# A change to a kernel

A Trainium2 kernel in raw Bass. Each change is traced through the code before it is run; then its result is given, and at the end why.

## The inputs

From the reference program:

~~~python
kernel_name = 'mk_prb_d1_jaxref_r4_f2f730'
~~~

The reference program's inputs, by name, type and shape:

~~~text
L0_attn_x: float32 [16, 512, 256]
L0_attn_Wq: float32 [256, 256]
L0_attn_Wk: float32 [256, 256]
L0_attn_Wv: float32 [256, 256]
L0_attn_Wo: float32 [256, 256]
L0_ffn_router_w: float32 [32, 256]
L0_ffn_router_bias: float32 [32]
L0_ffn_gate_w: float32 [32, 128, 256]
L0_ffn_up_w: float32 [32, 128, 256]
L0_ffn_down_w: float32 [32, 256, 128]
L0_ffn_sgate_w: float32 [512, 256]
L0_ffn_sup_w: float32 [512, 256]
L0_ffn_sdown_w: float32 [256, 512]
~~~

## The kernel

This version passes the check below. Parts that the changes do not touch are left out, as marked.

~~~python
from contextlib import ExitStack
import numpy as np
import concourse.bass as bass
from concourse import mybir
F32 = mybir.dt.float32
BF16 = mybir.dt.bfloat16
I32 = mybir.dt.int32
U32 = mybir.dt.uint32
ALU = mybir.AluOpType
ACT = mybir.ActivationFunctionType
AX = mybir.AxisListType
P = 128
BATCH, SEQ, D = 16, 512, 256
NT = SEQ // P
KC = D // P
NH, DH = 16, 16
NG, GH = 4, 4
E, TOPK, HE, HS = 32, 4, 128, 512
NM = HS // P
TOKENS = BATCH * SEQ
NPART = 3
Q_PART = [0, 0, 0, 1, 1, 2]
K_PART = [0, 1, 2, 0, 1, 0]
NSTACK = len(Q_PART)
KROWS = NSTACK * DH
MROWS = KROWS + NPART
# ... lines 27 to 35 left out
MAX_UNITS = [(0, 0, 4, 4), (1, 0, 4, 2), (2, 0, 2, 1), (2, 2, 2, 1), (3, 0, 2, 1), (3, 2, 2, 1)]
NU1 = len(MAX_UNITS)
NU2 = GH + 1
# ... lines 39 to 108 stand in the diff
    table = nc.dram_tensor("table", (TABLE, 2), I32, kind="Internal").ap()
    y_dram = nc.dram_tensor("y_dram", (TOKENS * TOPK, D), F32, kind="Internal").ap()
    ctx = ExitStack()
    with ctx:
        def sb(name, shape, dt=F32, where=None):
            return (where or ctx).enter_context(nc.sbuf_tensor(name, shape, dt))
        def sem(name):
            return ctx.enter_context(nc.semaphore(name))
# ... lines 117 to 119 left out
        counts = sb("counts", [P, E])
        ps_g = [ctx.enter_context(nc.psum_tensor(f"ps_g{i}", [P, 512], F32)) for i in range(3)]
        ps_u = [ctx.enter_context(nc.psum_tensor(f"ps_u{i}", [P, 2, 512], F32)) for i in range(2)]
# ... lines 123 to 127 left out
def phase_a(nc, sb_, sem, ident, identb, iota_e, counts, ps_g, ps_u, ps_av, x, wqkvr, wo, wgu_s, wd_s, bias,
            rope_cos, rope_sin, values, sum_dram, table):
    stack = ExitStack()
    with stack:
# ... lines 132 to 136 left out
        w_d = sb("w_d", [P, NM, D])
# ... lines 138 to 142 left out
        before = sb("before", [P, P], BF16)
# ... lines 144 to 151 left out
        xn = sb("xn", [P, NT, D])
        xn_t = sb("xn_t", [P, KC, SEQ])
# ... lines 154 to 158 left out
        q_t = sb("q_t", [P, NPART, KC, SEQ], BF16)
        k_t = sb("k_t", [P, NPART, KC, SEQ], BF16)
        v_new = sb("v_new", [P, NT, D])
        logits = sb("logits", [P, NT, E])
        q_st = sb("q_st", [P, NH, SEQ], BF16)
# ... lines 164 to 168 left out
        neg_t = sb("neg_t", [NPART * GH, 2, SEQ], BF16)
        probs = [sb(f"probs{i}", [P, NU2, 1024]) for i in range(2)]
        av = sb("av", [P, SEQ])
        rden = sb("rden", [P, NT, GH])
        attn = sb("attn", [P, NT, D])
        attn_t = sb("attn_t", [P, KC, SEQ])
        th = sb("th", [P, 2, SEQ])
        gth = sb("gth", [P, SEQ])
        hid = sb("hid", [P, NM, SEQ])
# ... lines 178 to 192 left out
        slotf = sb("slotf", [P, NT * TOPK])
        slot = sb("slot", [P, NT * TOPK], I32)
        dest_f = sb("dest_f", [P, NT * TOPK])
        entry = sb("entry", [P, NT * TOPK, 2], I32)
# ... lines 197 to 203 stand in the diff
        scattered = sem("scattered")
        xn_ready, parts_ready, v_placed = sem("xn_ready"), sem("parts_ready"), sem("v_placed")
        v_ready = sem("v_ready")
        passed_pool, passed_dve, passed_sp = sem("passed_pool"), sem("passed_dve"), sem("passed_sp")
        neg_parts, tanh_done, av_out, exps, chosen_ready = \
            sem("neg_parts"), sem("tanh_done"), sem("av_out"), sem("exps"), sem("chosen_ready")
        pe = {n: sem("pe_" + n) for n in ("xT", "qk", "vr", "qT", "kT", "gate", "up", "s1", "negT", "s2", "av", "avT",
                                          "aT", "sum", "rank")}
        dve_front, dve_chain, pool_chain, ex_ready, rope1 = \
            sem("dve_front"), sem("dve_chain"), sem("pool_chain"), sem("ex_ready"), sem("rope1")
        STACK_DMAS = NSTACK * 2
        SCATTERS = 2 * 16 * NT * TOPK
        def done(name, b, k):
            return b * TIMES[name] + k + 1
# ... lines 218 to 234 stand in the diff
            def link(self, b, ins, apart=False):
                ins.then_inc(self.s, 1)
                self.k = self.k % self.per + 1
                self.eng.wait_ge(self.s, b * self.per + self.k)
                if apart:
                    hold(self.eng, self.passed)
            def closed(self):
                assert self.k == self.per, (self.k, self.per)
        @block.sync
        def _(sp):
            sp.dma_start(w_qkvr[:, :, :], wqkvr.rearrange("(c p) n -> p c n", p=P)).then_inc(weights, 16)
            sp.dma_start(cos[:, :, :], rope_cos.rearrange("(t p) c -> p t c", p=P)).then_inc(weights, 16)
            sp.dma_start(sin[:, :, :], rope_sin.rearrange("(t p) c -> p t c", p=P)).then_inc(weights, 16)
            sp.dma_start(bias_bc[:, :], bias.partition_broadcast(P)).then_inc(weights, 16)
            sp.dma_start(w_gu[:, :, :], wgu_s.rearrange("(c p) n -> p c n", p=P)).then_inc(weights, 16)
            sp.dma_start(w_d[:, :, :], wd_s.rearrange("(c p) n -> p c n", p=P)).then_inc(weights, 16)
            sp.dma_start(w_o[:, :, :], wo.rearrange("(c p) n -> p c n", p=P)).then_inc(weights, 16)
            def tokens(dram, b):
                return dram[bass.ds(b * SEQ, SEQ), :].rearrange("(t p) d -> p t d", p=P)
            def stack_rows(nb, step, env):
                sp.wait_ge(S["q_t"], done("q_t", nb, NT - 1))
                sp.wait_ge(S["k_t"], done("k_t", nb, NT - 1))
                for c in range(KC):
                    if not env[3]:
                        sp.wait_ge(pe["s2"], nb * NG * NU2 - (KC - 1 - c) * 2 * NU2)
                    for dst, src, which in ((q_st, q_t, Q_PART), (k_st, k_t, K_PART)):
                        for s in range(NSTACK):
                            sp.dma_start(dst[DH * s:DH * (s + 1), 8 * c:8 * c + 8, :],
                                         src[:, which[s], c, :]
                                         ).then_inc(stacked[c], 16)
# ... lines 265 to 271 stand in the diff
                    if env[0].get((("xT", 0), 0)):
                        x_load(b + 1)
# ... lines 274 to 282 stand in the diff
                    sp.dma_start(tokens(sum_dram, b), osum[:, :, :]).then_inc(sum_out, 16)
            sp.dma_start(xin[:, :, :], tokens(x, 0)).then_inc(x_in, 16)
            sp.wait_ge(inited, 1)
# ... lines 286 to 292 stand in the diff
            blank = probs[0][:, :, :].rearrange("p u n -> p (u n)")[:, 0:2 * TABLE // P].bitcast(I32)
            chain = Chain(pool, pool_chain, 4 * NT, passed_pool)
            made = [0]
# ... lines 296 to 327 left out
            def qkv(nb, step, env):
                t = step[1]
                pool.wait_ge(S["rope"], done("rope", nb, t))
                chain.link(nb, pool.tensor_tensor(rqk[:], rp1[:, t % 2, :], rp2[:, t % 2, :], ALU.add))
                if not (env[3] and t < 2):
                    pool.wait_ge(pe["kT"], NT * nb + t - 1)
                hold(pool, passed_pool)
                chain.link(nb, pool.tensor_copy(parts[:, t % 2, 0, :], rqk[:]))
                pool.wait_ge(parts_ready, NT * nb + t)
                chain.link(nb, pool.tensor_tensor(rres[:], rqk[:], parts[:, t % 2, 0, :], ALU.subtract), apart=True)
                chain.link(nb, pool.tensor_copy(parts[:, t % 2, 1, :], rres[:]))
                pool.tensor_tensor(parts[:, t % 2, 2, :], rres[:], parts[:, t % 2, 1, :],
                                   ALU.subtract).then_inc(parts_ready, 1)
# ... lines 341 to 363 stand in the diff
            def xT(nb, step, env):
                t, bank = step[1], env[0][step, 0][0]
                act.wait_ge(pe["xT"], NT * nb + t + 1)
                if t == 0 and not env[3]:
                    act.wait_ge(pe["up"], NM * nb)
                nc.scalar.activation(xn_t[:, :, t * P:(t + 1) * P],
# ... lines 370 to 376 stand in the diff
                    if not env[3]:
                        act.wait_ge(chosen_ready, nb)
                nc.scalar.activation(v_new[:, t, :], ps_g[bank][:, 0:D], ACT.Copy).then_inc(v_ready, 1)
                nc.scalar.activation(logits[:, t, :], ps_g[bank][:, D:D + E], ACT.Copy).then_inc(S["logits"], 1)
            def partsT(nb, step, env):
                t = step[1]
                for k, (dst, p_, n) in enumerate(((q_t, "qT", "q_t"), (k_t, "kT", "k_t"))):
                    bank = env[0][step, k][0]
                    act.wait_ge(pe[p_], NT * nb + t + 1)
                    if t == 0 and k == 0:
                        for c in range(KC):
                            act.wait_ge(stacked[c], 16 * STACK_DMAS * nb)
                    nc.scalar.activation(
# ... lines 390 to 396 stand in the diff
                    act.wait_ge(S["hidden"], done("hidden", b, m - 2))
                else:
# ... lines 399 to 415 stand in the diff
                _, g, u = step
                act.wait_ge(pe["s2"], NG * NU2 * b + NU2 * g + u + 1)
                if u == 0:
                    act.wait_ge(pe["av"], NG * b + (g - 1 if g >= 2 else 0))
                nc.scalar.activation(probs[g % 2][:, u, :], ps_u[env[1][step][0]][:, :, :].rearrange("p a n -> p (a n)"),
                                     ACT.Exp, scale=SCALE).then_inc(S["probs"], 1)
            def out_av(b, step, env):
                g = step[1]
                act.wait_ge(pe["av"], NG * b + g + 1)
                act.wait_ge(pe["avT"], NG * b + g)
                nc.scalar.activation(av[:, :], ps_av[:, :], ACT.Copy).then_inc(av_out, 1)
            def aT(b, step, env):
                p_, bank = step[1], env[0][step, 0][0]
                act.wait_ge(pe["aT"], 2 * b + p_ + 1)
                act.wait_ge(pe["sum"], 2 * b)
# ... lines 431 to 447 stand in the diff
                    ins = nc.vector.bn_stats(stats[:, t, :], xin[:, t, :])
                front.link(nb, ins, apart=True)
                for t in range(NT):
# ... lines 451 to 468 stand in the diff
                                            ALU.mult).then_inc(xn_ready, 1)
            def qkv(nb, step, env):
                t, bank = step[1], env[0][step, 0][0]
                dve.wait_ge(pe["qk"], NT * nb + t + 1)
                if not (env[3] and t < 2):
                    dve.wait_ge(parts_ready, NT * nb + t - 1)
                def halves(a):
                    return a.rearrange("p (g s c) -> p g s c", g=2 * KC, s=2)
                nc.vector.tensor_tensor(rp1[:, t % 2, :].rearrange("p (g c) -> p g c", c=P),
                                        ps_g[bank][:, :].rearrange("p (g c) -> p g c", c=P),
                                        cos[:, t:t + 1, :].broadcast_to([P, 2 * KC, P]), ALU.mult).then_inc(rope1, 1)
                nc.vector.tensor_tensor(halves(rp2[:, t % 2, :]), halves(ps_g[bank][:, :])[:, :, ::-1, :],
                                        sin[:, t:t + 1, :].rearrange("p o (s c) -> p o s c", s=2
                                                                     ).broadcast_to([P, 2 * KC, 2, P // 2]), ALU.mult
# ... lines 483 to 497 stand in the diff
                i, h0, nh, per_bank = MAX_UNITS[u]
                ps = ps_u[env[1][step][0]]
                n = (i + 1) * P
                if u == 0:
                    dve.wait_ge(neg_parts, NG * b + max(0, g - 1))
                dve.wait_ge(pe["s1"], NG * NU1 * b + NU1 * g + u + 1)
# ... lines 504 to 507 left out
                nc.vector.tensor_reduce(neg[:, g % 2, i, h0:h0 + nh], src, AX.X, ALU.max, negate=True
                                        ).then_inc(S["row_max"], 1)
            def negsplit(b, step, env):
# ... lines 511 to 520 left out
            def avT(b, step, env):
                g, bank = step[1], env[0][step, 0][0]
                ps = ps_g[bank][:, :].rearrange("p (t h c) -> p t h c", t=NT, c=2 * DH)
                dve.wait_ge(pe["avT"], NG * b + g + 1)
                dve.wait_ge(pe["aT"], 2 * b)
                dve.wait_ge(S["attn"], NG * b + g)
                back.link(b, nc.vector.reciprocal(rden[:], ps[:, :, :, DH]))
                nc.vector.tensor_tensor(
                    attn[:, :, g * GH * DH:(g + 1) * GH * DH].rearrange("p t (h c) -> p t h c", c=DH),
# ... lines 530 to 536 stand in the diff
                    dve.wait_ge(sum_out, 16 * b)
                nc.vector.tensor_tensor(osum[:, 2 * p_:2 * p_ + 2, :],
                                        ps_u[u][:, p_, :].rearrange("p (t n) -> p t n", t=2),
                                        xres[:, 2 * p_:2 * p_ + 2, :], ALU.add).then_inc(S["sums"], 1)
            def route(b, step, env):
                dve.wait_ge(S["logits"], done("logits", b, NT - 1))
                dve.wait_ge(exps, b)
# ... lines 544 to 546 left out
                    ins = nc.vector.max(top_v[:, t, :], lg[:, t, :])
                back.link(b, ins, apart=True)
                for t in range(NT):
# ... lines 550 to 556 stand in the diff
                    top_f[:].rearrange("p t (j o) -> p (t j) o", o=1).broadcast_to([P, NT * TOPK, E]), ALU.is_equal))
                dve.wait_ge(pe["rank"], b)
                with nc.allow_low_precision(reason="zeros and ones are exact"):
                    nc.vector.tensor_reduce(chosen[:], onehot[:].rearrange("p t j e -> p t e j"), AX.X, ALU.add
                                            ).then_inc(chosen_ready, 1)
                top1 = top_v[:, :, 0:1]
# ... lines 563 to 572 stand in the diff
                def bc(a):
                    return a.rearrange("p (t o) -> p t o", o=1).broadcast_to([P, NT, TOPK])
                back.link(b, nc.vector.tensor_tensor(pr4[:], exo[:, :, E:E + TOPK], bc(zs[:, 1, :]), ALU.mult))
                back.link(b, nc.vector.tensor_reduce(zs[:, 2, :], pr4[:], AX.X, ALU.add))
                back.link(b, nc.vector.tensor_scalar(zs[:, 2, :], zs[:, 2, :], 1e-12, None, ALU.max))
# ... lines 578 to 588 stand in the diff
                back.link(b, ins)
                back.link(b, nc.vector.tensor_reduce(slotf[:], onehot[:].rearrange("p t j e -> p (t j) e"), AX.X,
# ... lines 591 to 602 stand in the diff
            def bank_of(step, k, env):
# ... lines 604 to 627 stand in the diff
                ps = bank_of(step, 0, env)
                pe_.wait_ge(xn_ready, NT * nb + t + 1)
# ... lines 630 to 644 stand in the diff
                for k, name in enumerate(("qT", "kT")):
                    ps = bank_of(step, k, env)[:, :].bitcast(BF16)
                    for a in range(NPART * KC):
                        lo = D * k + P * (a % KC)
# ... lines 649 to 663 stand in the diff
                ps = unit_of(step, env)
                if u == 0 and g % 2 == 0:
                    pe_.wait_ge(stacked[g // 2], 16 * STACK_DMAS * (b + 1))
# ... lines 667 to 676 left out
                ins.then_inc(pe["s1"], 1)
            def negT(b, step, env):
                g = step[1]
                ps = bank_of(step, 0, env)[:, :].bitcast(BF16)
                pe_.wait_ge(neg_parts, NG * b + g + 1)
                for t in range(NT):
                    ins = nc.tensor.transpose(ps[0:NPART * GH, t * P:(t + 1) * P],
                                              neg_p[:, g % 2, t, :, :].rearrange("p a h -> p (a h)"), identb[:])
                ins.then_inc(pe["negT"], 1)
            def s2(b, step, env):
# ... lines 687 to 693 stand in the diff
                else:
                    pieces = [(j // 2, (j % 2) * 2 * P, 2, GH * g + j) for j in range(GH)]
                    masks = [(0, 2 * P, 2), (1, 2 * P, 2)]
# ... lines 697 to 711 left out
            def av_(b, step, env):
# ... lines 713 to 718 left out
                for kt in range(NT):
                    n = SEQ - kt * P
                    for j in range(GH):
                        if kt == 2:
                            rhs = pr[:, GH, j * 2 * P:j * 2 * P + n]
                        else:
                            lo = {0: 0, 1: SEQ, 3: SEQ + 3 * P}[kt]
                            rhs = pr[:, j, lo:lo + n]
                        ins = nc.tensor.matmul(ps_av[2 * DH * j:2 * DH * (j + 1), kt * P:SEQ],
                                               v_pad[:, kt, GH * g + j, :], rhs, start=(kt == 0), stop=(kt == NT - 1),
                                               skip_group_check=True)
                ins.then_inc(pe["av"], 1)
            def avT(b, step, env):
                g = step[1]
                ps = bank_of(step, 0, env)
                pe_.wait_ge(av_out, NG * b + g + 1)
                for t in range(NT):
                    ins = nc.tensor.transpose(ps[:, t * P:(t + 1) * P], av[:, t * P:(t + 1) * P], ident[:])
                ins.then_inc(pe["avT"], 1)
            def aT(b, step, env):
                p_ = step[1]
                ps = bank_of(step, 0, env)
                pe_.wait_ge(S["attn"], done("attn", b, NG - 1))
                for t in range(2):
                    for c in range(KC):
                        lo = (t * KC + c) * P
# ... lines 745 to 760 stand in the diff
                        ins = nc.tensor.matmul(ps[:, p_, (t % 2) * D:(t % 2 + 1) * D], attn_t[:, c, t * P:(t + 1) * P],
                                               w_o[:, c, :], start=False, stop=(c == KC - 1), skip_group_check=True)
                ins.then_inc(pe["sum"], 1)
            def rank(b, step, env):
                ps = bank_of(step, 0, env)
                pe_.wait_ge(chosen_ready, b + 1)
                ch = chosen[:].rearrange("p t e -> p (t e)")
                nc.tensor.matmul(ps[:, 0:NT * E], before[:], ch, start=True, stop=False, skip_group_check=True)
                for k in range(1, NT):
                    nc.tensor.matmul(ps[:, k * E:NT * E], ones[:], ch[:, 0:(NT - k) * E], start=False, stop=False,
                                     skip_group_check=True)
                for k in range(NT):
                    ins = nc.tensor.matmul(ps[:, NT * E:(NT + 1) * E], ones[:], ch[:, k * E:(k + 1) * E], start=False,
                                           stop=(k == NT - 1), skip_group_check=True)
# ... lines 775 to 781 stand in the diff
    stack = ExitStack()
    with stack:
# ... lines 784 to 786 left out
        w_d = sb("we_d", [P, E, D])
# ... lines 788 to 814 left out
        ws, plan, plan_pe, ready = sem("ws"), sem("plan"), sem("plan_pe"), sem("ready")
# ... lines 816 to 838 left out
        def _(sp):
            sp.wait_ge(filled, 16 * E)
            sp.wait_ge(ready, 1)
            def stage(n, k, first):
                if k % 4:
                    return
                _, places = nc.values_load_multi_w_load_instructions(
# ... lines 846 to 1000 left out
            def link(ins):
                n_[0] += 1
                ins.then_inc(dchain, 1)
                dve.wait_ge(dchain, n_[0])
# ... lines 1005 to 1064 left out
    stack = ExitStack()
# ... lines 1066 to 1147 left out
~~~

## The check

Each version is built for the chip and then run in the instruction-level simulator with its race detector on. The run must end, and the outputs must be finite and agree with the reference within bounds. A version can fail by a data race, a semaphore race, a deadlock, NaN or inf, wrong values, a read of memory that it has not written, or a refusal by the build. The simulator fills memory that was never written with NaN and refuses most reads of bytes that still belong to an earlier tile.

## Change 1, to the kernel above

~~~diff
--- before.py
+++ after.py
@@ -39,70 +39,55 @@
 def hold(eng, passed):
     eng.sem_inc(passed, 1)
 def attention_steps(with_next):
-    s = [("ffn", 0), ("ffn", 1)]
-    s += [("s1", 0, 0), ("s1", 0, 1), ("route",), ("s1", 0, 2), ("ffn", 2), ("s1", 0, 3), ("s1", 0, 4), ("s1", 0, 5),
-          ("negsplit", 0)]
-    s += [("ffn", 3), ("negT", 0), ("s1", 1, 0), ("s1", 1, 1), ("rank",)]
-    if with_next:
-        s += [("ln",)]
-    nxt = {1: [], 2: [], 3: [], 4: []}
-    if with_next:
-        nxt = {1: [("xT", 0), ("xT", 1), ("xT", 2), ("xT", 3)],
-               2: [("qkv", 0), ("qkv", 1)], 3: [("partsT", 0), ("qkv", 2)],
-               4: [("partsT", 1), ("qkv", 3)]}
+    def nxt(*steps):
+        return list(steps) if with_next else []
+    s = [("route",), ("gate", 0), ("s1", 0, 0), ("up", 0), ("s1", 0, 1), ("gate", 1), ("exps",), ("s1", 0, 2), ("up", 1),
+         ("s1", 0, 3), ("rankA",), ("gate", 2), ("s1", 0, 4), ("up", 2), ("s1", 0, 5), ("negsplit", 0)]
+    fill = {
+        1: [[("up", 3), ("rank",), ("rankB",)], [("copy",)] + nxt(("lnA",)), nxt(("lnB",)) + [("rankC",)], [("scat", 0)] + nxt(("lnC",)),
+            nxt(("xT", 0), ("xT", 1), ("xT", 2), ("xT", 3)), nxt(("qk", 0)), nxt(("vr", 0))],
+        2: [[("av", 0)], nxt(("qk", 1)), [("avT", 0)] + nxt(("vr", 1)), [("scat", 1)], nxt(("qk", 2)), nxt(("vr", 2)),
+            nxt(("partsT", 0))],
+        3: [[("av", 1)], nxt(("qk", 3)), [("avT", 1)] + nxt(("vr", 3)), [], nxt(("partsT", 1)), [],
+            nxt(("partsT", 2))],
+    }
     for g in range(1, NG):
-        if g > 1:
-            s += [("s1", g, 0), ("negT", g - 1), ("s1", g, 1)]
-        fill = list(nxt[g])
+        f = fill[g]
+        if g == 1:
+            s += [("gate", 3)]
+        s += [("negT", g - 1), ("s1", g, 0)] + f[0] + [("s1", g, 1)] + f[1]
         for u in range(2, NU1):
-            s += [("s1", g, u)]
-            if u == 3 and fill:
-                s += [fill.pop(0)]
-            s += [("s2", g - 1, u - 2)]
-            if u == 2 and g > 1:
-                s += [("av", g - 2)]
-            if u == 4 and fill:
-                s += [fill.pop(0)]
-            if u == 4 and g > 1:
-                s += [("avT", g - 2)]
-        s += [("negsplit", g), ("s2", g - 1, 4)] + fill
-    s += nxt[4][:1]
-    s += [("negT", NG - 1), ("av", NG - 2)] + nxt[4][1:] + [("s2", NG - 1, 0), ("s2", NG - 1, 1), ("avT", NG - 2),
-          ("s2", NG - 1, 2), ("s2", NG - 1, 3), ("s2", NG - 1, 4)]
-    if with_next:
-        s += [("partsT", 2)]
-    s += [("av", NG - 1), ("down",)]
-    if with_next:
-        s += [("partsT", 3), ("stack",)]
-    s += [("avT", NG - 1), ("aT", 0), ("aT", 1), ("oproj", 0), ("oproj", 1)]
+            s += [("s1", g, u), ("s2", g - 1, u - 2)] + f[u]
+        s += [("negsplit", g), ("s2", g - 1, 4)] + f[6]
+    s += [("negT", 3), ("av", 2)] + nxt(("partsT", 3), ("stack",)) + [("scat", 2), ("scat", 3), ("s2", 3, 0), ("s2", 3, 1),
+          ("avT", 2), ("s2", 3, 2), ("s2", 3, 3), ("s2", 3, 4), ("down", 0), ("down", 1), ("av", 3), ("down", 2),
+          ("avT", 3), ("down", 3), ("aT", 0), ("aT", 1), ("oproj", 0), ("oproj", 1)]
     return s
-FIRST_STEPS = [("ln",)] + [("xT", t) for t in range(NT)] + [("qkv", 0), ("qkv", 1)] + \
-    [("partsT", 0), ("qkv", 2), ("partsT", 1), ("qkv", 3), ("partsT", 2), ("partsT", 3), ("stack",)]
-BANKS_OF = {"ffn": ("hidden", "hidden"), "negT": ("neg_t",), "avT": ("attn",), "xT": ("xn_t",), "qkv": ("rope", "logits"),
-            "partsT": ("q_t", "k_t"), "aT": ("attn_t",), "rank": ("slots",)}
-NEXT_STEPS = ("ln", "xT", "qkv", "partsT", "stack")
+FIRST_STEPS = [("lnA",), ("lnB",), ("lnC",)] + [("xT", t) for t in range(NT)] + \
+    [("qk", 0), ("vr", 0), ("qk", 1), ("vr", 1), ("partsT", 0), ("qk", 2), ("vr", 2), ("partsT", 1), ("qk", 3),
+     ("vr", 3), ("partsT", 2), ("partsT", 3), ("stack",)]
+BANKS_OF = {"gate": ("hidden",), "up": ("hidden",), "negT": ("neg_t",), "avT": ("attn",), "xT": ("xn_t",), "qk": ("rope",),
+            "vr": ("logits",), "partsT": ("q_t", "k_t"), "aT": ("attn_t",), "rank": ("ranked",)}
+NEXT_STEPS = ("lnA", "lnB", "lnC", "xT", "qk", "vr", "partsT", "stack")
 TIMES = {"hidden": NM, "neg_t": NG, "attn": NG, "xn_t": NT, "rope": NT, "logits": NT, "q_t": NT, "k_t": NT,
-         "attn_t": 2, "slots": 1, "row_max": NG * NU1, "probs": NG * NU2, "sums": 2}
-def bank_plan(steps, nbanks=3):
-    plan, last, seen, n = {}, [None] * nbanks, {}, 0
+         "attn_t": 2, "ranked": 1, "row_max": NG * NU1, "probs": NG * NU2, "sums": 2}
+def plans(steps, last_banks, last_units):
+    banks, units, last_banks, last_units = {}, {}, list(last_banks), list(last_units)
+    nb = nu = 0
     for step in steps:
+        idx, ahead = step[1] if len(step) > 1 else 0, int(step[0] in NEXT_STEPS)
         for k, name in enumerate(BANKS_OF.get(step[0], ())):
-            b = n % nbanks
-            n += 1
-            plan[step, k] = (b, last[b])
-            idx = step[1] if len(step) > 1 else 0
-            last[b] = (name, idx, step[0] in NEXT_STEPS)
-    return plan
-def unit_plan(steps):
-    plan, last, n = {}, [None, None], 0
-    for step in steps:
-        if step[0] in ("s1", "s2", "down"):
-            u = n % 2
-            n += 1
-            plan[step] = (u, last[u])
-            last[u] = {"s1": lambda: ("row_max", step[1] * NU1 + step[2]), "s2": lambda: ("probs", step[1] * NU2 + step[2]),
-                       "down": lambda: ("sums", 1)}[step[0]]()
-    return plan
+            banks[step, k] = (nb, last_banks[nb])
+            last_banks[nb] = (name, idx, ahead)
+            nb = (nb + 1) % len(last_banks)
+        if step[0] in ("s1", "s2") or step == ("down", 0):
+            units[step] = (nu, last_units[nu])
+            last_units[nu] = {"s1": ("row_max", idx * NU1 + step[-1], 0), "s2": ("probs", idx * NU2 + step[-1], 0),
+                              "down": ("sums", 1, 0)}[step[0]]
+            nu = (nu + 1) % len(last_units)
+    return banks, units, last_banks, last_units
+def one_later(last):
+    return [u and (u[0], u[1], u[2] - 1) for u in last]
 def block_kernel(nc, x, wqkvr, wo, wgu_s, wd_s, bias, wgu_e, wd_e, rope_cos, rope_sin, out):
     values = nc.dram_tensor("values", (E * REGION, D), F32, kind="Internal").ap()
     sum_dram = nc.dram_tensor("sum_dram", (TOKENS, D), F32, kind="Internal").ap()
@@ -197,7 +182,7 @@
         xs = sb("xs", [P, NT, D])
         S = {n: sem(n) for n in TIMES}
         consts, weights, inited, table_set = sem("consts"), sem("weights"), sem("inited"), sem("table_set")
-        copied = sem("copied")
+        xs_ready, slots = sem("xs_ready"), sem("slots")
         x_in, x_res, sum_out = sem("x_in"), sem("x_res"), sem("sum_out")
         stacked = [sem("stacked0"), sem("stacked1")]
         neg_rows = [sem("neg_rows0"), sem("neg_rows1")]
@@ -218,17 +203,19 @@
         block = stack.enter_context(nc.Block())
         body = attention_steps(True)
         tail = attention_steps(False)
-        def run(eng, handlers, per=None):
-            def steps(order, b, nb, first):
-                bp, up = bank_plan(order), unit_plan(order)
+        def run(eng, handlers):
+            def steps(order, b, nb, first, last_banks, last_units):
+                bp, up, lb, lu = plans(order, last_banks, last_units)
                 for step in order:
                     if step[0] in handlers:
                         handlers[step[0]](nb if step[0] in NEXT_STEPS else b, step, (bp, up, b, first))
-            steps(FIRST_STEPS, 0, 0, True)
-            steps(body, 0, 1, False)
+                return lb, lu
+            lb, lu = steps(FIRST_STEPS, 0, 0, True, [None] * 3, [None] * 2)
+            lb, lu = steps(body, 0, 1, False, one_later(lb), lu)
+            lb, lu = one_later(lb), one_later(lu)
             with eng.Fori(1, BATCH - 1) as b:
-                steps(body, b, b + 1, False)
-            steps(tail, BATCH - 1, None, False)
+                assert (lb, lu) == tuple(map(one_later, steps(body, b, b + 1, False, lb, lu)))
+            steps(tail, BATCH - 1, None, False, lb, lu)
         class Chain:
             def __init__(self, eng, s, per, passed):
                 self.eng, self.s, self.per, self.passed, self.k = eng, s, per, passed, 0
@@ -265,7 +252,7 @@
             def x_load(nb):
                 sp.wait_ge(xn_ready, NT * nb)
                 sp.dma_start(xin[:, :, :], tokens(x, nb)).then_inc(x_in, 16)
-            def ffn(b, step, env):
+            def gate(b, step, env):
                 if step[1] == 0:
                     sp.wait_ge(S["sums"], 2 * b)
                     sp.dma_start(xres[:, :, :], tokens(x, b)).then_inc(x_res, 16)
@@ -274,9 +261,8 @@
             def neg_store(b, step, env):
                 g = step[1]
                 sp.wait_ge(S["neg_t"], done("neg_t", b, g))
-                for p_ in range(NPART):
-                    sp.dma_start(q_st[KROWS + p_:KROWS + p_ + 1, GH * g:GH * g + GH, :],
-                                 neg_t[GH * p_:GH * p_ + GH, g % 2, :]).then_inc(neg_rows[g % 2], 16)
+                sp.dma_start(q_st[KROWS:MROWS, GH * g:GH * g + GH, :],
+                             neg_t[:, g % 2, :]).then_inc(neg_rows[g % 2], 16)
             def store(b, step, env):
                 if step[1] == 1:
                     sp.wait_ge(S["sums"], 2 * b + 2)
@@ -286,7 +272,7 @@
             sp.dma_start(table.rearrange("(p r) c -> p (r c)", p=P),
                          probs[0][:, :, :].rearrange("p u n -> p (u n)")[:, 0:2 * TABLE // P].bitcast(I32)
                          ).then_inc(table_set, 16)
-            run(sp, {"stack": stack_rows, "ffn": ffn, "negT": neg_store, "oproj": store})
+            run(sp, {"stack": stack_rows, "gate": gate, "negT": neg_store, "oproj": store})
             sp.wait_ge(sum_out, 16 * BATCH)
         @block.gpsimd
         def _(pool):
@@ -341,23 +327,24 @@
                 if t == NT - 1:
                     chain.closed()
             def place_v(b, step, env):
-                if step[1] == 1:
+                if step[1] == 0:
                     pool.wait_ge(v_ready, NT * (b + 1))
                     pool.wait_ge(pe["av"], NG * b)
                     hold(pool, passed_pool)
                     pool.tensor_copy(v_pad[:, :, :, 0:DH], v_new[:].rearrange("p t (h r) -> p t h r", r=DH)
                                      ).then_inc(v_placed, 1)
             def scatter(b, step, env):
-                pool.wait_ge(copied, b + 1)
-                pool.wait_ge(S["slots"], b + 1)
+                t = step[1]
+                pool.wait_ge(xs_ready, NT * b + NT)
+                pool.wait_ge(slots, b + 1)
                 hold(pool, passed_pool)
-                for k in range(NT * TOPK):
+                for k in range(TOPK * t, TOPK * (t + 1)):
                     pool.indirect_dma_start(table[:, :], bass.IndirectOffsetOnAxis(ap=slot[:, k:k + 1], axis=0),
                                             entry[:, k, :], None).then_inc(scattered, 16)
                     pool.indirect_dma_start(values[:, :], bass.IndirectOffsetOnAxis(ap=slot[:, k:k + 1], axis=0),
                                             xs[:, k // TOPK, :], None).then_inc(scattered, 16)
             pool.wait_ge(table_set, 16)
-            run(pool, {"qkv": qkv, "ffn": place_v, "rank": scatter})
+            run(pool, {"qk": qkv, "up": place_v, "scat": scatter})
             pool.wait_ge(scattered, SCATTERS * BATCH)
         @block.scalar
         def _(act):
@@ -370,7 +357,7 @@
                                      ps_g[bank][:, 0:D].rearrange("p (c n) -> p c n", c=KC), ACT.Copy
                                      ).then_inc(S["xn_t"], 1)
             def qkv(nb, step, env):
-                t, bank = step[1], env[0][step, 1][0]
+                t, bank = step[1], env[0][step, 0][0]
                 act.wait_ge(pe["vr"], NT * nb + t + 1)
                 if t == 0:
                     act.wait_ge(v_placed, nb)
@@ -390,7 +377,7 @@
                         dst[:, :, :, t * P:(t + 1) * P].rearrange("p a c n -> p (a c) n"),
                         ps_g[bank][:, :].bitcast(BF16)[:, 0:NPART * D].rearrange("p (a n) -> p a n", n=P), ACT.Copy
                     ).then_inc(S[n], 1)
-            def ffn(b, step, env):
+            def gate(b, step, env):
                 m = step[1]
                 act.wait_ge(pe["gate"], NM * b + m + 1)
                 if m >= 2:
@@ -399,17 +386,18 @@
                     act.wait_ge(S["hidden"], NM * b)
                 nc.scalar.activation(th[:, m % 2, :], ps_g[env[0][step, 0][0]][:, :], ACT.Tanh, scale=0.5
                                      ).then_inc(tanh_done, 1)
-                if m == 0:
-                    act.wait_ge(xn_ready, NT * (b + 1))
-                    act.wait_ge(scattered, SCATTERS * b)
-                    nc.scalar.activation(xs[:], xn[:], ACT.Copy).then_inc(copied, 1)
+            def copy(b, step, env):
+                act.wait_ge(xn_ready, NT * (b + 1))
+                act.wait_ge(scattered, SCATTERS * b)
+                for t in range(NT):
+                    nc.scalar.activation(xs[:, t, :], xn[:, t, :], ACT.Copy).then_inc(xs_ready, 1)
             def negT(b, step, env):
                 g, bank = step[1], env[0][step, 0][0]
                 act.wait_ge(pe["negT"], NG * b + g + 1)
                 if g >= 2:
-                    act.wait_ge(neg_rows[g % 2], 16 * NPART * (2 * b + g // 2))
+                    act.wait_ge(neg_rows[g % 2], 16 * (2 * b + g // 2))
                 else:
-                    act.wait_ge(neg_rows[g % 2], 16 * NPART * 2 * b)
+                    act.wait_ge(neg_rows[g % 2], 16 * 2 * b)
                 nc.scalar.activation(neg_t[:, g % 2, :], ps_g[bank][:, :].bitcast(BF16)[0:NPART * GH, 0:SEQ],
                                      ACT.Copy).then_inc(S["neg_t"], 1)
             def s2(b, step, env):
@@ -431,17 +419,17 @@
                 nc.scalar.activation(
                     attn_t[:, :, 2 * p_ * P:2 * (p_ + 1) * P].rearrange("p c (t n) -> p t c n", t=2),
                     ps_g[bank][:, :].rearrange("p (t c n) -> p t c n", t=2, c=KC), ACT.Copy).then_inc(S["attn_t"], 1)
-            def rank(b, step, env):
+            def exponentials(b, step, env):
                 act.wait_ge(ex_ready, b + 1)
                 nc.scalar.activation(exo[:, :, :], ex[:, :, :], ACT.Exp).then_inc(exps, 1)
             act.wait_ge(table_set, 16)
-            run(act, {"xT": xT, "qkv": qkv, "partsT": partsT, "ffn": ffn, "negT": negT, "s2": s2, "av": out_av, "aT": aT,
-                      "rank": rank})
+            run(act, {"xT": xT, "vr": qkv, "partsT": partsT, "gate": gate, "copy": copy, "negT": negT, "s2": s2,
+                      "av": out_av, "aT": aT, "exps": exponentials})
         @block.vector
         def _(dve):
-            front = Chain(dve, dve_front, 2 + 3 + 3 * 4, passed_dve)
-            back = Chain(dve, dve_chain, NM + 3 * NG + NG + 6 + 13, passed_dve)
-            def ln(nb, step, env):
+            front = Chain(dve, dve_front, 2 + 3 + 3 * 3, passed_dve)
+            back = Chain(dve, dve_chain, NM + 3 * NG + NG + 6 + 12, passed_dve)
+            def ln_a(nb, step, env):
                 dve.wait_ge(x_in, 16 * (nb + 1))
                 dve.wait_ge(xn_ready, NT * nb)
                 for t in range(NT):
@@ -451,18 +439,20 @@
                     ins = nc.vector.bn_aggr(mv[:, t, :], stats[:, t, :])
                 front.link(nb, ins)
                 front.link(nb, nc.vector.tensor_scalar(ve[:], mv[:, :, 1], EPS, None, ALU.add))
+            def ln_b(nb, step, env):
                 front.link(nb, nc.vector.tensor_scalar(rs_t[:].bitcast(I32), ve[:].bitcast(I32), 1, None,
                                                        ALU.arith_shift_right))
                 front.link(nb, nc.vector.tensor_scalar(rs[:].bitcast(I32), rs_t[:].bitcast(I32), -1.0, MAGIC,
                                                        ALU.mult, ALU.add))
-                for _ in range(4):
+                for _ in range(3):
                     front.link(nb, nc.vector.scalar_tensor_tensor(out=rs_t[:], in0=rs[:], scalar=-0.5, in1=rs[:],
                                                                   op0=ALU.mult, op1=ALU.mult))
                     front.link(nb, nc.vector.tensor_tensor(rs_t[:], rs_t[:], ve[:], ALU.mult))
                     front.link(nb, nc.vector.scalar_tensor_tensor(out=rs[:], in0=rs_t[:], scalar=1.5, in1=rs[:],
                                                                   op0=ALU.add, op1=ALU.mult))
                 front.closed()
-                dve.wait_ge(copied, nb)
+            def ln_c(nb, step, env):
+                dve.wait_ge(xs_ready, NT * nb)
                 dve.wait_ge(pe["xT"], NT * nb)
                 for t in range(NT):
                     nc.vector.tensor_scalar(xn[:, t, :], xin[:, t, :], mv[:, t, 0:1], rs[:, t:t + 1], ALU.subtract,
@@ -483,15 +473,16 @@
                                         ).then_inc(S["rope"], 1)
             def ffn(b, step, env):
                 m = step[1]
+                (g_bank, _), (u_bank, _) = env[0][("gate", m), 0], env[0][step, 0]
                 dve.wait_ge(tanh_done, NM * b + m + 1)
                 dve.wait_ge(S["hidden"], NM * b + m)
                 back.link(b, nc.vector.scalar_tensor_tensor(out=gth[:], in0=th[:, m % 2, :], scalar=1.0,
-                                                            in1=ps_g[env[0][step, 0][0]][:, :], op0=ALU.add,
+                                                            in1=ps_g[g_bank][:, :], op0=ALU.add,
                                                             op1=ALU.mult))
                 dve.wait_ge(pe["up"], NM * b + m + 1)
                 dve.wait_ge(pe["sum"], 2 * b)
                 nc.vector.scalar_tensor_tensor(out=hid[:, m, :], in0=gth[:], scalar=0.5,
-                                               in1=ps_g[env[0][step, 1][0]][:, :], op0=ALU.mult, op1=ALU.mult
+                                               in1=ps_g[u_bank][:, :], op0=ALU.mult, op1=ALU.mult
                                                ).then_inc(S["hidden"], 1)
             def s1(b, step, env):
                 _, g, u = step
@@ -530,7 +521,7 @@
                     ps[:, :, :, 0:DH], rden[:].rearrange("p t (h o) -> p t h o", o=1).broadcast_to([P, NT, GH, DH]),
                     ALU.mult).then_inc(S["attn"], 1)
             def oproj(b, step, env):
-                p_, u = step[1], env[1][("down",)][0]
+                p_, u = step[1], env[1][("down", 0)][0]
                 dve.wait_ge(pe["sum"], 2 * b + p_ + 1)
                 if p_ == 0:
                     dve.wait_ge(x_res, 16 * (b + 1))
@@ -550,7 +541,6 @@
                     ins = nc.vector.max_index(top_i[:, t, :], top_v[:, t, :], lg[:, t, :])
                 back.link(b, ins)
                 back.link(b, nc.vector.tensor_copy(top_f[:], top_i[:, :, 0:TOPK]))
-                dve.wait_ge(scattered, SCATTERS * b)
                 back.link(b, nc.vector.tensor_tensor(
                     onehot[:].rearrange("p t j e -> p (t j) e"),
                     iota_e[:].rearrange("p (o e) -> p o e", o=1).broadcast_to([P, NT * TOPK, E]),
@@ -563,10 +553,10 @@
                 nc.vector.tensor_tensor(ex[:, :, 0:E], lg[:], top1.broadcast_to([P, NT, E]), ALU.subtract)
                 nc.vector.tensor_tensor(ex[:, :, E:E + TOPK], top_v[:, :, 0:TOPK],
                                         top1.broadcast_to([P, NT, TOPK]), ALU.subtract).then_inc(ex_ready, 1)
+                dve.wait_ge(S["ranked"], b)
                 back.link(b, nc.vector.tensor_tensor(base[:], counts[:], region[:], ALU.add))
-            def rank(b, step, env):
-                bank = env[0][step, 0][0]
-                dve.wait_ge(S["slots"], b)
+            def rank_a(b, step, env):
+                dve.wait_ge(scattered, SCATTERS * b)
                 dve.wait_ge(exps, b + 1)
                 back.link(b, nc.vector.tensor_reduce(zs[:, 0, :], exo[:, :, 0:E], AX.X, ALU.add))
                 back.link(b, nc.vector.reciprocal(zs[:, 1, :], zs[:, 0, :]))
@@ -578,11 +568,16 @@
                 back.link(b, nc.vector.reciprocal(zs[:, 3, :], zs[:, 2, :]))
                 back.link(b, nc.vector.tensor_tensor(
                     entry[:, :, 1].bitcast(F32).rearrange("p (t j) -> p t j", t=NT), pr4[:], bc(zs[:, 3, :]), ALU.mult))
+            def rank_b(b, step, env):
+                bank = env[0][("rank",), 0][0]
+                dve.wait_ge(slots, b)
                 dve.wait_ge(pe["rank"], b + 1)
                 ps = ps_g[bank][:, 0:NT * E].rearrange("p (t e) -> p t e", t=NT)
                 back.link(b, nc.vector.tensor_tensor(
                     pos[:], ps, base[:].rearrange("p (o e) -> p o e", o=1).broadcast_to([P, NT, E]), ALU.add))
-                back.link(b, nc.vector.tensor_tensor(counts[:], counts[:], ps_g[bank][:, NT * E:(NT + 1) * E], ALU.add))
+                nc.vector.tensor_tensor(counts[:], counts[:], ps_g[bank][:, NT * E:(NT + 1) * E], ALU.add
+                                        ).then_inc(S["ranked"], 1)
+            def rank_c(b, step, env):
                 for t in range(NT):
                     ins = nc.vector.tensor_tensor(onehot[:, t, :, :], onehot[:, t, :, :],
                                                   pos[:, t:t + 1, :].broadcast_to([P, TOPK, E]), ALU.mult)
@@ -591,12 +586,12 @@
                                                      ALU.add))
                 back.link(b, nc.vector.tensor_copy(entry[:, :, 0], dest_f[:]))
                 back.link(b, nc.vector.tensor_scalar(dest_f[:], dest_f[:], float(SEQ * TOPK), None, ALU.add))
-                nc.vector.tensor_copy(slot[:], slotf[:]).then_inc(S["slots"], 1)
+                nc.vector.tensor_copy(slot[:], slotf[:]).then_inc(slots, 1)
             dve.wait_ge(consts, N_CONSTS)
             dve.wait_ge(weights, 16 * 7)
             nc.vector.tensor_scalar(region[:], iota_e[:], float(REGION), None, ALU.mult)
-            run(dve, {"ln": ln, "qkv": qkv, "ffn": ffn, "s1": s1, "negsplit": negsplit, "avT": avT, "oproj": oproj,
-                      "route": route, "rank": rank})
+            run(dve, {"lnA": ln_a, "lnB": ln_b, "lnC": ln_c, "qk": qkv, "up": ffn, "s1": s1, "negsplit": negsplit,
+                      "avT": avT, "oproj": oproj, "route": route, "rankA": rank_a, "rankB": rank_b, "rankC": rank_c})
             back.closed()
         @block.tensor
         def _(pe_):
@@ -604,24 +599,15 @@
                 bp, up, b, first = env
                 bank, prev = bp[step, k]
                 if prev is not None:
-                    name, idx, nxt = prev
-                    pe_.wait_ge(S[name], done(name, b + 1 if nxt and not first else b, idx))
-                elif not first:
-                    for name, n in TIMES.items():
-                        if name in ("xn_t", "rope", "logits", "q_t", "k_t"):
-                            pe_.wait_ge(S[name], n * (b + 1))
-                        elif name in ("hidden", "neg_t", "attn", "attn_t", "slots"):
-                            pe_.wait_ge(S[name], n * b)
+                    name, idx, ahead = prev
+                    pe_.wait_ge(S[name], done(name, b + ahead - int(first), idx))
                 return ps_g[bank]
             def unit_of(step, env):
                 bp, up, b, first = env
                 unit, prev = up[step]
                 if prev is not None:
-                    name, idx = prev
-                    pe_.wait_ge(S[name], done(name, b, idx))
-                else:
-                    for name in ("row_max", "probs", "sums"):
-                        pe_.wait_ge(S[name], TIMES[name] * b)
+                    name, idx, ahead = prev
+                    pe_.wait_ge(S[name], done(name, b + ahead - int(first), idx))
                 return ps_u[unit]
             def xT(nb, step, env):
                 t = step[1]
@@ -630,15 +616,16 @@
                 for c in range(KC):
                     ins = nc.tensor.transpose(ps[:, c * P:(c + 1) * P], xn[:, t, c * P:(c + 1) * P], ident[:])
                 ins.then_inc(pe["xT"], 1)
-            def qkv(nb, step, env):
-                t = step[1]
-                pe_.wait_ge(S["xn_t"], done("xn_t", nb, t))
-                for k, (name, lo, n) in enumerate((("qk", 0, 2 * D), ("vr", 2 * D, D + E))):
-                    ps = bank_of(step, k, env)
+            def project(name, lo, n):
+                def handler(nb, step, env):
+                    t = step[1]
+                    pe_.wait_ge(S["xn_t"], done("xn_t", nb, t))
+                    ps = bank_of(step, 0, env)
                     for c in range(KC):
                         ins = nc.tensor.matmul(ps[:, 0:n], xn_t[:, c, t * P:(t + 1) * P], w_qkvr[:, c, lo:lo + n],
                                                start=(c == 0), stop=(c == KC - 1))
                     ins.then_inc(pe[name], 1)
+                return handler
             def partsT(nb, step, env):
                 t = step[1]
                 pe_.wait_ge(parts_ready, NT * nb + t + 1)
@@ -649,15 +636,16 @@
                         ins = nc.tensor.transpose(ps[:, a * P:(a + 1) * P], parts[:, t % 2, a // KC, lo:lo + P],
                                                   identb[:])
                     ins.then_inc(pe[name], 1)
-            def ffn(b, step, env):
-                m = step[1]
-                for k, name in enumerate(("gate", "up")):
-                    ps = bank_of(step, k, env)
+            def hidden_part(name, k):
+                def handler(b, step, env):
+                    m = step[1]
+                    ps = bank_of(step, 0, env)
                     for c in range(KC):
                         lo = HS * k + P * m
                         ins = nc.tensor.matmul(ps[:, :], w_gu[:, c, lo:lo + P], xn_t[:, c, :], start=(c == 0),
                                                stop=(c == KC - 1))
                     ins.then_inc(pe[name], 1)
+                return handler
             def s1(b, step, env):
                 _, g, u = step
                 i, h0, nh, per_bank = MAX_UNITS[u]
@@ -687,7 +675,7 @@
                 _, g, u = step
                 ps = unit_of(step, env)
                 if u == 0:
-                    pe_.wait_ge(neg_rows[g % 2], 16 * NPART * (2 * b + g // 2 + 1))
+                    pe_.wait_ge(neg_rows[g % 2], 16 * (2 * b + g // 2 + 1))
                 if u < GH:
                     pieces = [(0, 0, 0, GH * g + u), (1, 0, 1, GH * g + u), (1, 3 * P, 3, GH * g + u)]
                     masks = [(0, SEQ, 1), (1, 3 * P, 2)]
@@ -745,16 +733,17 @@
                         ins = nc.tensor.transpose(ps[:, lo:lo + P], attn[:, 2 * p_ + t, c * P:(c + 1) * P], ident[:])
                 ins.then_inc(pe["aT"], 1)
             def down(b, step, env):
-                ps = unit_of(step, env)
-                pe_.wait_ge(S["hidden"], done("hidden", b, NM - 1))
-                for t in range(NT):
-                    for m in range(NM):
-                        nc.tensor.matmul(ps[:, t // 2, (t % 2) * D:(t % 2 + 1) * D], hid[:, m, t * P:(t + 1) * P],
-                                         w_d[:, m, :], start=(t % 2 == 0 and m == 0), stop=False,
-                                         skip_group_check=True)
+                t = step[1]
+                if t == 0:
+                    unit_of(step, env)
+                    pe_.wait_ge(S["hidden"], done("hidden", b, NM - 1))
+                ps = ps_u[env[1][("down", 0)][0]]
+                for m in range(NM):
+                    nc.tensor.matmul(ps[:, t // 2, (t % 2) * D:(t % 2 + 1) * D], hid[:, m, t * P:(t + 1) * P],
+                                     w_d[:, m, :], start=(t % 2 == 0 and m == 0), stop=False, skip_group_check=True)
             def oproj(b, step, env):
                 p_ = step[1]
-                ps = ps_u[env[1][("down",)][0]]
+                ps = ps_u[env[1][("down", 0)][0]]
                 pe_.wait_ge(S["attn_t"], done("attn_t", b, p_))
                 for t in (2 * p_, 2 * p_ + 1):
                     for c in range(KC):
@@ -775,7 +764,8 @@
                 ins.then_inc(pe["rank"], 1)
             pe_.wait_ge(consts, N_CONSTS)
             pe_.wait_ge(weights, 16 * 7)
-            run(pe_, {"xT": xT, "qkv": qkv, "partsT": partsT, "ffn": ffn, "s1": s1, "negT": negT, "s2": s2, "av": av_,
+            run(pe_, {"xT": xT, "qk": project("qk", 0, 2 * D), "vr": project("vr", 2 * D, D + E), "partsT": partsT,
+                      "gate": hidden_part("gate", 0), "up": hidden_part("up", 1), "s1": s1, "negT": negT, "s2": s2, "av": av_,
                       "avT": avT, "aT": aT, "down": down, "oproj": oproj, "rank": rank})
 def phase_bcd(nc, sb_, sem, ident, iota_e, counts, ps_g, ps_u, ps_av, wgu_e, wd_e, values, sum_dram, table, y_dram,
               out):
~~~

### Trace

1. The diff in order.
- `attention_steps` and `FIRST_STEPS`: new step order. `ffn` becomes `gate`/`up`, `qkv` becomes `qk`/`vr`, `ln` becomes `lnA/B/C`, `rank` becomes `rankA/rank/rankB/rankC`. New steps are `exps`, `copy`, `scat` and `down` 0-3.
- `BANKS_OF`, `TIMES`: `slots` becomes `ranked`. `plans` and `one_later` carry the last user of the three `ps_g` banks and two `ps_u` units across blocks.
- Semaphores: `copied` goes; `xs_ready` and `slots` arrive.
- SP: `neg_store` uses one DMA instead of three; `neg_rows` thresholds lose `NPART`.
- Pool: `place_v` runs at `up` 0; the scatter is split by t.
- ACT: `copy` makes four activations; `exps` is its own step.
- DVE: layer norm in three parts with three Newton rounds, chain lengths 14 and one less; rank in three parts; the `scattered` wait moves from `route` to `rank_a`.
- PE: split projections, split FFN, split `down`, carried bank waits.

2. Bank count. `FIRST_STEPS` uses 4 xT + 4 qk + 4 vr + 8 partsT = 20. The body uses 4 gate + 4 up + 1 rank + 4 negT + 4 avT + 2 aT + 20 = 39, and each `plans` call restarts at `nb = nu = 0`. Does a restart lose a predecessor? No: `last_banks` is indexed by bank. After the body the lists are `attn` 3 in bank 0, `attn_t` 0 in bank 1, `attn_t` 1 in bank 2. After `one_later` their ahead is -1, and `done(name, b + ahead - int(first), idx)` gives block b-1. From the first sequence ahead is 1, then 0 after `one_later`: with b = 0 this names `q_t`/`k_t` of block 0. Inside the first sequence 0 + 1 - 1 = 0. Within a body, next-block steps give b+1. All right.

3. Units: 24 s1 + 20 s2 + 1 down = 45, so `down` takes unit 0 and the next `s1 0 0` also takes unit 0. Its predecessor is `("sums", 1, -1)`, so PE waits for both sums of block b-1. The Fori assertion compares a tuple of two lists; all banks and units are replaced in one body, so the result repeats and the assertion holds.

4. Body bank trace for circular waits: gate0 0, up0 1, gate1 2, up1 0, gate2 1, up2 2, gate3 0, negT0 1, up3 2, rank 0, xT0-3 1,2,0,1, qk0 2, vr0 0, negT1 1, qk1 2, avT0 0, vr1 1, qk2 2, vr2 0, partsT0 1 and 2.
- `rank` waits `hidden` 3, whose `up3` PE issues just before it; DVE reaches `up` 3 before `rankB`.
- partsT0's second bank waits `rope` 2. DVE at t = 2 waits `parts_ready` `NT * nb + 1`, only Pool's t = 0, which needs no partsT of this block. Pool t = 2 then waits `kT` 4nb+1, which is partsT0. No cycle.
- Then negT2 0, qk3 1, avT1 2, vr3 0, partsT1 1 and 2 (`rope` 3 needs `parts_ready` +2, Pool t = 1), partsT2 0 and 1 (Pool t = 2 needs kT of partsT0), negT3 2, partsT3 0 and 1 (Pool t = 3 needs partsT1), avT2 2, avT3 0, aT0 1, aT1 2.
Every predecessor is produced by work earlier in each queue.

5. The attention side. ACT `out_av` g waits `avT` 4b+g: av1 follows avT0, av2 follows avT1, av3 follows avT2 on PE. ACT `s2` at g = 2 waits av0, at g = 3 av1; both precede. The earlier `stack`: SP waits `pe["s2"]` 20nb for c = 1 while `s2 3 *` is still ahead on PE. Could SP starve it? Those steps need the g = 3 `neg_rows`, and SP handles `negT` 3 before `stack`. PE never waits on the new stack before the next block. The c = 0 rewrite waits 20nb-10, groups 0 and 1. Closed.

6. `neg_store`: destination `q_st[KROWS:MROWS, 4 heads, :]` is 3×4×512, source `neg_t[:, g % 2, :]` is 12×512. Order: source partition 4p+h goes to row p, head h, matching the former three pieces; the written transpose uses `p a h -> p (a h)`. The stack DMAs already pair 16×8×512 with 128×512, so this kind of shape is accepted. Each parity gets two DMAs a block. g = 0: ACT waits 16·2b; g = 2: 16(2b+1); PE waits 16(2b+1) then 16(2b+2). The g = 2 store cannot issue until ACT has seen g = 0 land, so no two share a count in flight. This heeds the Trainium skill's DMA page on completion increments of 16 and shared semaphores.

7. xs and scatter. `copy` writes `xs` after `scattered` 512b and `xn_ready` 4(b+1), adding 4 to `xs_ready`. Scatter waits 4b+4; `ln_c` for nb = b+1 waits 4(b+1). Does ACT reach `copy` before DVE's lnC? It comes two fills earlier, with only scatters of block b-1 needed. Scatter t takes k = 4t..4t+3, and all 16 occur in body and tail: 512 per block, last wait 8192. Closed.

8. `slot` and `entry` reuse: with the wait gone from `route`, what protects them? `route` writes `onehot`, not a scatter source. `rank_a` waits `scattered` before writing `entry[:, :, 1]`, and `rank_c` follows on DVE. `slot` is incremented last, after linked entry writes. `slotf` is protected by `dve.wait_ge(slots, b)` in `rank_b`.

9. `counts` is no longer linked. The VectorE page warns that DRAIN does not make a same-engine read-after-write safe. The next reader is `base` in `route`, behind `dve.wait_ge(S["ranked"], b)`. The PSUM reads of the rank bank are `pos`, linked, then `counts`, which increments `ranked`; PE waits on it before xT2. `exo`: ACT's next write follows `ex_ready` b+1, issued after DVE's linked `rank_a` reads. `ex` is guarded by `exps` b in `route`. `chosen` by `pe["rank"]` b. Closed.

10. Chain lengths. Front: stats, aggr, ve, shift, magic = 5, plus 9 = 14 = 2+3+9. Back: `rank_a` 7, `rank_b` 1, `rank_c` 4 (onehot, slotf, entry, dest_f) = 12; the former 13 included `counts`. Route's 6 are unchanged; its lines 544-546 are partly left out. Three Newton rounds from the shift seed, error about 3.4e-2, go to roughly 2e-3, 5e-6, then fp32 rounding. Values hold.

11. FFN: DVE at `up` m reads `env[0][("gate", m), 0]`, the same plan as PE. ACT gate2 waits `hidden` 0, issued by DVE before rankA. DVE rankA waits `exps`, which ACT runs before gate2. `xn_t` is overwritten after `pe["up"]` 4nb; up3 is PE's last read of it. `v_new` is guarded by `v_placed`, and `place_v` at `up` 0 still waits av 4b. `logits` is guarded by `chosen_ready`.

12. `down` in four parts: `unit_of` at t = 0 waits the previous probs of unit 0, and later t keep the same unit. `start` falls at t = 0 and t = 2, once per bank, as the PSUM page's `first_mm` rule asks; the intervening av3 and avT3 go to other PSUM tensors. DVE reads bank p_ only after `sum` 2b+p_+1.

13. The tail drops next-block steps but keeps copy, rank parts and all scatters; every engine computes the same plan from the same lists. SP's xT lookup returns none, so there is no surplus load.

14. No fault appears. The riskiest access is reuse of `ps_g` and `ps_u` across the loop edge, closed by `done(name, b + ahead - int(first), idx)` together with `one_later`; next is `counts`, closed by the `ranked` wait. The remaining risk sits in left-out lines. The forecast is a pass.

Verdict before the run: it passes the check (chance of passing: 85 in 100).

### Result

The version passed the check.

## Why change 1 passed

A near version deadlocked:

~~~text
DeadlockException: Deadlock detected!
simulate(): machine quiescent with 11 timeline(s) still parked — deadlock:
  Core 0: ACT waits for PE, PE waits for ACT.
  The program has branches, so an instruction said to be still to come may never run.
  Core 0: ACT is stuck at I-855 (Activation, kernel.py:356): pe_xT (Sem139) is 3 and must be >= 4. PE I-2367 (Matmult, kernel.py:617) would add 1, but comes 2 instructions after I-2365, where PE is stuck; 8 more instructions would add to it.
[cut]
~~~

From that version to this one (the hunks that bear on the fault; 3 others are left out):

~~~diff
--- before.py
+++ after.py
@@ -601,5 +601,5 @@
                 if prev is not None:
                     name, idx, ahead = prev
-                    pe_.wait_ge(S[name], done(name, b + ahead, idx))
+                    pe_.wait_ge(S[name], done(name, b + ahead - int(first), idx))
                 return ps_g[bank]
             def unit_of(step, env):
~~~

The place most easily broken is the new bank bookkeeping in the opening block. `plans` tags every next-block step with `ahead` 1, but `FIRST_STEPS` runs with `b` and `nb` both 0. The passing line `done(name, b + ahead - int(first), idx)` removes that extra block.

The near version has `done(name, b + ahead, idx)`. The four opening `xT` steps take banks 0, 1, 2, 0, so `xT` 3 reuses bank 0 after `("xn_t", 0, 1)`. Without the subtraction PE waits for `S["xn_t"]` >= 1·4 + 0 + 1 = 5. ACT has copied only three tiles and needs the fourth transpose first. With the subtraction the wait is for 1, already met.

The message fits: ACT is parked with `pe_xT` at 3, needing 4, and the missing increment is PE's I-2367, two instructions after I-2365, where PE is stuck. The eight further adders match four `xT` in the first body and four in the loop. The cut message does not print PE's own semaphore, but it says "PE waits for ACT", and of the two waits in PE's `xT` handler only the bank wait is on a semaphore that ACT raises, so this bank wait holds PE.

The deciding rule comes from the code: a wait must not need an increment that only follows it.

After the opening, `one_later` lowers the carried `ahead` at each block edge, so the same formula names the right block.

The trace in hindsight. The forecast was right. Step 2 decided it: it computed 0 + 1 - 1 = 0 for the first sequence, the subtraction the near version lacks. Steps 3 and 4 recount correctly: 45 units, and the 39 body bank uses follow the stated order. The recounts of 512 scatter increments a block, 8192 in all, 14 front links and 12 rank links also agree. 

Step 10 took route's 6 links partly on left-out lines; the run settles that the chain count closes. It also settles for the simulator the 12-partition `neg_store` DMA in step 6 and the unlinked `counts` update in step 9. It settles neither on a chip (not run).

To carry over. When a step planner carries the last user of a bank across blocks, compute the wait value for the first reuse inside the opening sequence, where the current and next block indices coincide, as well as at the loop edge.
